# A change to a kernel

A Trainium2 kernel in Tile for eight cores. Each change is traced through the code before it is run; then its result is given, and at the end why.

## The inputs

From the reference program:

~~~python
kernel_name = 'mk_seq_preln_d1_jaxref_r8_125019'
_drawn_inputs = setup_float32
def setup_float32(seed: int=0):
    np.random.seed(seed)
    _w = jnp.asarray
    def _L0_attn_setup():
        import jax, jax.numpy as jnp
        import numpy as np
        B, S, HID = (1, 256, 512)
        NH, NKV = (32, 8)
        HD = HID // NH
        GROUPS = NH // NKV
        ROPE_THETA = 10000.0
        def _rope_cos_sin(seq_len, head_dim, dtype=jnp.float32):
            inv_freq = 1.0 / ROPE_THETA ** (jnp.arange(0, head_dim, 2, dtype=jnp.float32) / head_dim)
            t = jnp.arange(seq_len, dtype=jnp.float32)
            freqs = jnp.outer(t, inv_freq)
            emb = jnp.concatenate([freqs, freqs], axis=-1)
            return (jnp.cos(emb).astype(dtype), jnp.sin(emb).astype(dtype))
        def _rotate_half(x):
            x1, x2 = jnp.split(x, 2, axis=-1)
            return jnp.concatenate([-x2, x1], axis=-1)
        def _apply_rope(x, cos, sin):
            return x * cos[None, None] + _rotate_half(x) * sin[None, None]
        key = jax.random.key(0)
        k1, k2, k3, k4, k5 = jax.random.split(key, 5)
        return {'hidden_states': jax.random.normal(k1, (B, S, HID), jnp.float32), 'Wq': jax.random.normal(k2, (NH * HD, HID), jnp.float32) * 0.02, 'Wk': jax.random.normal(k3, (NKV * HD, HID), jnp.float32) * 0.02, 'Wv': jax.random.normal(k4, (NKV * HD, HID), jnp.float32) * 0.02, 'Wo': jax.random.normal(k5, (HID, NH * HD), jnp.float32) * 0.02}
    _L0_attn_in = _L0_attn_setup()
    def _L0_ffn_setup():
        import jax, jax.numpy as jnp
        import numpy as np
        HIDDEN = 512
        INTER = 1376
        key = jax.random.key(0)
        k0, k1, k2, k3 = jax.random.split(key, 4)
        scale_h = 1.0 / np.sqrt(HIDDEN)
        scale_i = 1.0 / np.sqrt(INTER)
        return {'x': jax.random.normal(k0, (4, 32, HIDDEN), dtype=jnp.float32), 'w_gate': jax.random.normal(k1, (INTER, HIDDEN), dtype=jnp.float32) * scale_h, 'w_up': jax.random.normal(k2, (INTER, HIDDEN), dtype=jnp.float32) * scale_h, 'w_down': jax.random.normal(k3, (HIDDEN, INTER), dtype=jnp.float32) * scale_i}
    _L0_ffn_in = _L0_ffn_setup()
    _d = {'L0_attn_hidden_states': _L0_attn_in['hidden_states'], 'L0_attn_Wq': _L0_attn_in['Wq'], 'L0_attn_Wk': _L0_attn_in['Wk'], 'L0_attn_Wv': _L0_attn_in['Wv'], 'L0_attn_Wo': _L0_attn_in['Wo'], 'L0_ffn_w_gate': _L0_ffn_in['w_gate'], 'L0_ffn_w_up': _L0_ffn_in['w_up'], 'L0_ffn_w_down': _L0_ffn_in['w_down']}
    _x0 = _d['L0_attn_hidden_states']
    _d['L0_attn_hidden_states'] = jax.random.normal(jax.random.fold_in(jax.random.key(0), 1), (2, 1024, 512), dtype=_x0.dtype)
    del _x0
    return _d
def setup_float32(seed=0):
    import zlib
    import numpy as np
    out = dict(_drawn_inputs(seed))
    spreads = {}
    factors = {'L0_attn_Wq': 8.0, 'L0_attn_Wk': 8.0, 'L0_attn_Wv': 2.691, 'L0_attn_Wo': 2.788}
    for name, (base, spread) in spreads.items():
        noise = np.random.default_rng([zlib.crc32(name.encode()), seed]).standard_normal(out[name].shape)
        drawn = base * np.exp(spread * noise) if base else spread * noise
        out[name] = jnp.asarray(drawn.astype(out[name].dtype))
    for name, factor in factors.items():
        out[name] = (out[name] * factor).astype(out[name].dtype)
    return out
def setup_inputs():
    return {k: jnp.asarray(v).astype(jnp.bfloat16) for k, v in setup_float32(0).items()}
~~~

## The kernel

This version passes the check below.

~~~python
from contextlib import ExitStack
import numpy as np
import ml_dtypes
from concourse import bass, mybir
from concourse.libnrt import PhysicalAddress, get_dma_mask_from_physical, logical_to_physical_core_id
F32 = mybir.dt.float32
BF = mybir.dt.bfloat16
FP = mybir.dt.float16
I32 = mybir.dt.int32
AF = mybir.ActivationFunctionType
OP = mybir.AluOpType
AX = mybir.AxisListType
NEG = -1.0e9
GUESS = 28.0
THRESH = 0.2495
GROUPS = [list(range(8))]
def input_shard_spec():
    return {"L0_attn_hidden_states": ("core_a", None, None)}
def _tables():
    inv = 1.0 / 10000.0 ** (np.arange(0, 16, 2, dtype=np.float32) / 16.0)
    t = np.arange(1024, dtype=np.float32)
    fr = np.outer(t, inv)
    cos = np.concatenate([np.cos(fr), np.cos(fr)], -1)
    sin = np.concatenate([-np.sin(fr), np.sin(fr)], -1)
    cs = np.stack([cos, sin], 1).astype(np.float16)
    kcs = np.ascontiguousarray(cs.reshape(8, 128, 2, 16).transpose(1, 2, 0, 3))
    qcs = np.ascontiguousarray(cs.reshape(2, 128, 4, 2, 16).transpose(2, 1, 3, 0, 4))
    v = np.arange(32)
    p = np.arange(128)
    L = np.zeros((4, 128, 128), np.float32)
    for i in range(4):
        m = (4 * v[:, None] + i < p[None]) & (p[None] <= 4 * v[:, None] + i + 4)
        L[i] = np.tile(np.where(m, NEG, 0.0), (4, 1))
    R = np.tile(np.where(v[:, None] >= v[None], 1.0, 0.0), (4, 1))
    tt = np.arange(128)
    kk = np.arange(512)
    M = np.stack([np.where(kk[None] <= 4 * tt[:, None] + i, 0.0, NEG) for i in range(4)])
    pos = 4 * tt[None] + np.arange(4)[:, None]
    sh = np.select([pos < 1, pos < 2, pos < 4, pos < 8, pos < 16, pos < 32], [0.0, 6.0, 11.0, 16.0, 20.0, 24.0], GUESS) / 8.0
    G = np.stack([sh, -sh], -1).astype(np.float32)
    bf = ml_dtypes.bfloat16
    return G, kcs, qcs, L.astype(bf), R.astype(bf), M.astype(bf), np.eye(128, dtype=np.float32)
def kernel(tc, ins, outs):
    nc = tc.nc
    x = ins["L0_attn_hidden_states"]
    wq, wk, wv, wo = (ins["L0_attn_W" + s] for s in "qkvo")
    wg, wu, wd = ins["L0_ffn_w_gate"], ins["L0_ffn_w_up"], ins["L0_ffn_w_down"]
    out = outs[0]
    pid = nc.partition_id()
    own = pid % 4
    G_h, kcs_h, qcs_h, L_h, R_h, M_h, eye = _tables()
    dram = lambda a, n: nc.inline_tensor(a, name=n)
    kcs_d, qcs_d = dram(kcs_h, "kcs_d"), dram(qcs_h, "qcs_d")
    G_d = dram(G_h, "G_d")
    L_d, R_d, M_d = dram(L_h, "L_d"), dram(R_h, "R_d"), dram(M_h, "M_d")
    eyef_d = dram(eye.astype(np.float16), "eyef_d")
    eyeb_d = dram(eye.astype(ml_dtypes.bfloat16), "eyeb_d")
    with ExitStack() as es:
        sb = es.enter_context(tc.sbuf_pool(name="sb", bufs=1))
        wk_ = es.enter_context(tc.sbuf_pool(name="wk", bufs=2))
        pp = es.enter_context(tc.sbuf_pool(name="pp", bufs=4))
        sps = es.enter_context(tc.psum_pool(name="sps", bufs=3))
        spo = es.enter_context(tc.psum_pool(name="spo", bufs=1))
        spm = es.enter_context(tc.psum_pool(name="spm", bufs=1))
        def wide(dt=F32):
            return sps.tile([128, 2, 512 if dt == F32 else 1024], dt, name="S", tag="S")
        def bank(shape, dt=F32, big=False):
            if big:
                return sps.tile(shape, dt, name="S", tag="S")
            return spm.tile(shape, dt, name="mp", tag="misc")
        xT = sb.tile([128, 4, 1024], BF, name="xT")
        wkvT = sb.tile([128, 4, 256], BF, name="wkvT")
        wqT = sb.tile([128, 4, 512], BF, name="wqT")
        woT = sb.tile([128, 4, 512], BF, name="woT")
        wgT = sb.tile([128, 4, 1376], BF, name="wgT")
        wuT = sb.tile([128, 4, 1376], BF, name="wuT")
        wdT = sb.tile([128, 11, 512], BF, name="wdT")
        xo = sb.tile([128, 2, 512], BF, name="xo")
        kcs = sb.tile([128, 2, 8, 16], FP, name="kcs")
        qcs = sb.tile([128, 2, 2, 16], FP, name="qcs")
        Lm = sb.tile([128, 128], BF, name="Lm")
        Rm = sb.tile([128, 32], BF, name="Rm")
        Mk = sb.tile([128, 512], BF, name="Mk")
        idf = sb.tile([128, 128], FP, name="idf")
        idb = sb.tile([128, 128], BF, name="idb")
        onesb = sb.tile([128, 128], BF, name="onesb")
        Gs = sb.tile([128, 2, 2], F32, name="Gs")
        mhalf = sb.tile([128, 4], F32, name="mhalf")
        x0 = x[0]
        xor = x0.rearrange("(c t four) h -> t c (four h)", c=2, four=4)[:, :, bass.ds(own * 512, 512)]
        nc.vector.memset(mhalf[:], -0.5)
        nc.vector.memset(Gs[:, 1, 0:1], GUESS / 8.0)
        nc.vector.memset(Gs[:, 1, 1:2], -GUESS / 8.0)
        hot = sb.tile([128, 512], BF, name="hot")
        junk = sb.tile([128, 4], F32, name="junk")
        nc.vector.memset(onesb[:], 1.0 / 512.0)
        nc.vector.memset(hot[:], 0.0)
        nc.sync.dma_start_transpose(wkvT[:, :, 0:128], wk[:, :])
        nc.sync.dma_start_transpose(wqT[:], wq[:, :])
        nc.sync.dma_start_transpose(xT[:, :, 0:512], x0[0:512, :])
        nc.sync.dma_start_transpose(wkvT[:, :, 128:256], wv[:, :])
        nc.sync.dma_start_transpose(xT[:, :, 512:1024], x0[512:1024, :])
        nc.sync.dma_start(Mk[:], M_d.rearrange("i t k -> t i k")[:, bass.ds(own, 1), :])
        nc.sync.dma_start(Lm[:], L_d.rearrange("i t k -> t i k")[:, bass.ds(own, 1), :])
        nc.sync.dma_start(Rm[:], R_d[:])
        nc.sync.dma_start(idb[:], eyeb_d[:])
        nc.sync.dma_start_transpose(woT[:], wo[:, :])
        nc.sync.dma_start_transpose(wgT[:], wg[:, :])
        nc.sync.dma_start_transpose(wuT[:], wu[:, :])
        nc.sync.dma_start_transpose(wdT[:, 0:10, :], wd[:, 0:1280])
        nc.sync.dma_start_transpose(wdT[:, 10:11, :], wd[:, 1248:1376])
        nc.scalar.dma_start(xo[:, 0:1, :], xor[:, 0:1, :])
        nc.gpsimd.dma_start(idf[:], eyef_d[:])
        nc.gpsimd.dma_start(qcs[:], qcs_d.rearrange("i t a c d -> t i (a c d)")[:, bass.ds(own, 1), :])
        nc.gpsimd.dma_start(kcs[:], kcs_d[:])
        nc.gpsimd.dma_start(xo[:, 1:2, :], xor[:, 1:2, :])
        nc.gpsimd.dma_start(Gs[:, 0:1, :], G_d.rearrange("i t k -> t i k")[:, bass.ds(own, 1), :])
        KT = [sb.tile([128, 2, 512], FP, name=f"KT{b}") for b in range(2)]
        V = [sb.tile([128, 4, 8, 32], BF, name=f"V{b}") for b in range(2)]
        ktok = [sb.tile([128, 4, 8, 32], FP, name=f"ktok{b}") for b in range(2)]
        qtok = [sb.tile([128, 32, 32], FP, name=f"qtok{c}") for c in range(2)]
        qsel = [sb.tile([128, 2, 4, 32], FP, name=f"qsel{c}") for c in range(2)]
        for b in range(2):
            nc.vector.memset(qtok[b][:, :, 16:32], 0.0)
            nc.vector.memset(qsel[b][:, :, :, 16:32], 0.0)
            nc.vector.memset(ktok[b][:, :, :, 17:32], 0.0)
            nc.vector.memset(ktok[b][:, :, :, 16:17], 32.0)
            nc.vector.memset(V[b][:, :, :, 17:32], 0.0)
            nc.vector.memset(V[b][:, :, :, 16:17], 1.0)
        class Stats:
            def __init__(self, n, name):
                self.n = n
                self.st = sb.tile([128, n, 6], F32, name=name + "_st")
                self.mv = sb.tile([128, n, 2], F32, name=name + "_mv")
                self.rs = sb.tile([128, n], F32, name=name + "_rs")
            def bn(self, k, src):
                nc.vector.bn_stats(self.st[:, k, :], src)
            def rstd(self):
                for k in range(self.n):
                    nc.vector.bn_aggr(self.mv[:, k, :], self.st[:, k, :])
                nc.vector.tensor_scalar(self.rs[:], self.mv[:, :, 1], 1e-5, None, OP.add)
                nc.gpsimd.tensor_tensor(self.rs[:], self.rs[:], mhalf[:, 0:self.n], OP.pow)
                return self
        wC = sb.tile([128, 4, 256], FP, name="wkvC")
        def centred(a, eng):
            cs = slice(128 * a, 128 * a + 128)
            mp = wide()
            for c in range(4):
                nc.tensor.matmul(mp[:, 0, 0:128], onesb[:], wkvT[:, c, cs], start=c == 0, stop=c == 3)
            yield
            mean = mp[:, 0, 0:128]
            if eng is nc.gpsimd:
                wm = sb.tile([128, 128], F32, name="wm")
                nc.scalar.copy(wm[:], mean)
                mean = wm[:]
            eng.tensor_tensor(wC[:, :, cs], wkvT[:, :, cs], mean.unsqueeze(1).to_broadcast([128, 4, 128]), OP.subtract)
        def kv_project(b, pv, a):
            cs = slice(128 * a, 128 * a + 128)
            for k in range(4):
                kt = 4 * b + k
                for c in range(4):
                    nc.tensor.matmul(pv[:, k, cs], xT[:, c, kt * 128:(kt + 1) * 128], wC[:, c, cs],
                                     start=c == 0 and k % 2 == 0 and a == 0, stop=c == 3, skip_group_check=True)
        kraws = [sb.tile([128, 4, 8, 16], FP, name=f"kraw{b}") for b in range(2)]
        kcss = [sb.tile([128, 2, 4, 16], FP, name=f"kcs{b}") for b in range(2)]
        def kv_rope(b, eng, lo, n):
            ks = slice(lo, lo + n)
            kraw = kraws[b]
            t1 = sb.tile([128, n, 8, 16], FP, name=f"kt1{b}{lo}")
            t2 = sb.tile([128, n, 8, 16], FP, name=f"kt2{b}{lo}")
            eng.tensor_tensor(t1[:], kraw[:, ks], kcss[b][:, 0, ks, :].unsqueeze(2).to_broadcast([128, n, 8, 16]), OP.mult)
            for d, s in ((slice(0, 8), slice(8, 16)), (slice(8, 16), slice(0, 8))):
                eng.tensor_tensor(t2[:, :, :, d], kraw[:, ks, :, s], kcss[b][:, 1, ks, d].unsqueeze(2).to_broadcast([128, n, 8, 8]), OP.mult)
            eng.tensor_tensor(ktok[b][:, ks, :, 0:16], t1[:], t2[:], OP.add)
        def k_transpose(b, tp):
            for h in range(2):
                for k in range(4):
                    nc.tensor.transpose(tp[:, h, k, :], ktok[b][:, k, 4 * h:4 * h + 4, :], idf[:])
        sq = [sb.tile([128, 4, 512], BF, name=f"xsq{b}") for b in range(2)]
        krs = [sb.tile([128, 4], F32, name=f"krs{b}") for b in range(2)]
        def square(b, c, eng):
            src = xT[:, c, 512 * b:512 * b + 512]
            if eng is nc.scalar:
                nc.scalar.activation(sq[b][:, c], src, AF.Square)
            else:
                eng.tensor_tensor(sq[b][:, c], src, src, OP.mult)
        def sums(b, a, st):
            for k in range(4):
                for c in range(4):
                    src = sq[b][:, c, k * 128:(k + 1) * 128] if a else xT[:, c, 512 * b + k * 128:512 * b + (k + 1) * 128]
                    nc.tensor.matmul(st[:, b, a, k:k + 1], src, onesb[:, 0:1], start=b == 0 and a == 0 and k == 0 and c == 0, stop=c == 3, skip_group_check=True)
        def krstd(b, st):
            m, rs = sb.tile([128, 4], F32, name=f"km{b}"), krs[b]
            nc.vector.tensor_copy(m[:], st[:, b, 0, :])
            yield
            nc.vector.tensor_tensor(m[:], m[:], m[:], OP.mult)
            yield
            nc.vector.scalar_tensor_tensor(rs[:], st[:, b, 1, :], 1e-5, m[:], OP.add, OP.subtract)
            nc.gpsimd.tensor_tensor(rs[:], rs[:], mhalf[:], OP.pow)
        def kscale(b, eng):
            eng.tensor_tensor(kcss[b][:], kcs[:, :, 4 * b:4 * b + 4, :], krs[b][:].unsqueeze(1).unsqueeze(3).to_broadcast([128, 2, 4, 16]), OP.mult)
        def v_out(b, pv):
            for k in range(4):
                nc.scalar.activation(V[b][:, k, :, 0:16], pv[:, k, 128:256].rearrange("p (g d) -> p g d", d=16), AF.Identity, scale=krs[b][:, k:k + 1])
        wq5 = wqT[:].rearrange("p k (h g j d) -> p k h j g d", h=2, g=4, j=4)
        def transpose4(src, dt, idt, name):
            tp = bank([128, 4, 128], dt)
            for k in range(4):
                nc.tensor.transpose(tp[:, k, :], src[:, k * 128:(k + 1) * 128], idt[:])
            t = wk_.tile([128, 4, 128], dt, name=name)
            nc.vector.tensor_copy(t[:], tp[:])
            yield
            return t
        def q_norm(c, st):
            xn = wk_.tile([128, 512], FP, name="xn")
            nc.vector.tensor_scalar(xn[:], xo[:, c, :], st.mv[:, 0, 0:1], st.rs[:, 0:1], OP.subtract, OP.mult)
            return xn
        def q_project(c, xnT):
            mp = bank([128, 32, 16], F32, True)
            for h in range(2):
                for k in range(4):
                    nc.tensor.matmul(mp[:, 16 * h:16 * h + 16, :].rearrange("p (j g) d -> p j g d", g=4), xnT[:, k, :], wq5[:, k, h],
                                     start=k == 0 and h == 0, stop=k == 3, skip_group_check=True)
            return mp
        def q_out(c, mp):
            qraw = wk_.tile([128, 32, 16], FP, name="qraw")
            sq = wk_.tile([128, 32, 16], F32, name="sq")
            nc.scalar.copy(qraw[:], mp[:])
            nc.scalar.activation(sq[:], mp[:], AF.Square)
            return qraw, sq
        def q_rope(c, qraw):
            q = qtok[c]
            t1 = wk_.tile([128, 32, 16], FP, name="qo1")
            t2 = wk_.tile([128, 32, 16], FP, name="qo2")
            nc.vector.tensor_tensor(t1[:], qraw[:], qcs[:, 0, c, :].unsqueeze(1).to_broadcast([128, 32, 16]), OP.mult)
            yield
            for d, s in ((slice(0, 8), slice(8, 16)), (slice(8, 16), slice(0, 8))):
                nc.vector.tensor_tensor(t2[:, :, d], qraw[:, :, s], qcs[:, 1, c, d].unsqueeze(1).to_broadcast([128, 32, 8]), OP.mult)
                yield
            nc.vector.tensor_tensor(q[:, :, 0:16], t1[:], t2[:], OP.add)
        def q_back(c, sq):
            q, big = qtok[c], c == 0
            n2 = wk_.tile([128, 32], F32, name="n2")
            top = wk_.tile([128, 1], F32, name="top")
            sel = wk_.tile([128, 32], F32, name="sel")
            qs = wk_.tile([128, 2, 4, 64], FP, name="qs")
            nc.vector.tensor_reduce(n2[:], sq[:], AX.X, OP.add)
            nc.vector.tensor_reduce(top[:], n2[:], AX.X, OP.max)
            yield
            nc.vector.scalar_tensor_tensor(qs[:].rearrange("p h j (g d) -> p (h j g) d", d=16), n2[:].unsqueeze(2).to_broadcast([128, 32, 16]), top[:],
                                           q[:, :, 0:16], OP.is_ge, OP.mult)
            nc.vector.tensor_tensor(qs[:, :, 0:2], qs[:, :, 0:2], qs[:, :, 2:4], OP.add)
            nc.vector.tensor_tensor(qsel[c][:, :, :, 0:16], qs[:, :, 0].rearrange("p h (g d) -> p h g d", d=16),
                                    qs[:, :, 1].rearrange("p h (g d) -> p h g d", d=16), OP.add)
            nc.vector.tensor_scalar(sel[:], n2[:], top[:], None, OP.is_ge)
            yield
            tp = bank([128, 2, 128], FP)
            for h in range(2):
                nc.tensor.transpose(tp[:, h, :], qsel[c][:, h], idf[:])
            pass
            qsT = wk_.tile([128, 2, 128], FP, name="qsT")
            nc.vector.tensor_copy(qsT[:], tp[:])
            yield
            mx = wk_.tile([128, 2], F32, name="smx")
            for kb in range(c + 1):
                if kb:
                    yield
                S = bank([128, 512], F32)
                for h in range(2):
                    nc.tensor.matmul(S[:], qsT[:, h, :], KT[kb][:, h, :], start=h == 0, stop=h == 1)
                if kb == c:
                    tr = wk_.tile([128, 512], BF, name="trash")
                    nc.vector.tensor_tensor_reduce(tr[:], S[:], Mk[:], 1.0, NEG * 4, OP.add, OP.max, mx[:, kb:kb + 1])
                else:
                    nc.vector.tensor_reduce(mx[:, kb:kb + 1], S[:], AX.X, OP.max)
            if c == 1:
                nc.vector.tensor_tensor(mx[:, 0:1], mx[:, 0:1], mx[:, 1:2], OP.max)
            nc.vector.tensor_scalar(mx[:, 0:1], mx[:, 0:1], -1.0 / 32.0, Gs[:, c, 0:1], OP.mult, OP.add)
            nc.vector.tensor_scalar(q[:, :, 16], sel[:], mx[:, 0:1], Gs[:, c, 1:2], OP.mult, OP.add)
            yield
            return (yield from q_transpose(c, False))
        def q_transpose(c, big):
            q = qtok[c]
            QT = wk_.tile([128, 2, 4, 128], FP, name="QT")
            tp = bank([128, 2, 4, 128], FP, big)
            for h in range(2):
                for j in range(4):
                    nc.tensor.transpose(tp[:, h, j, :], q[:, 16 * h + 4 * j:16 * h + 4 * j + 4, :], idf[:])
            for h in range(2):
                nc.vector.tensor_copy(QT[:, h], tp[:, h])
            yield
            return QT
        fl = sb.tile([128, 2, 2, 4, 4], F32, name="fl")
        def flag():
            mn = sb.tile([128, 1], BF, name="flm")
            bad = sb.tile([1, 1], I32, name="flb")
            nc.vector.tensor_reduce(mn[:], fl[:].rearrange("p c h j g -> p (c h j g)"), AX.X, OP.min)
            yield
            mp = bank([1, 1], F32, True)
            nc.tensor.matmul(mp[:], mn[:], onesb[:, 0:1], start=True, stop=True)
            nc.vector.tensor_scalar(bad[:], mp[:], THRESH, None, OP.is_lt)
            return nc.values_load(bad[0:1, 0:1], min_val=0, max_val=1)
        def true_max(c):
            q = qtok[c]
            nc.vector.memset(q[:, :, 16:17], 0.0)
            QT = run(q_transpose(c, True))
            ml = sb.tile([128, c + 1, 32], F32, name=f"ml{c}")
            for hd in range(32):
                h, j, gg = hd // 16, hd // 4 % 4, hd % 4
                r = slice(32 * gg, 32 * gg + 32)
                for kb in range(c + 1):
                    S = bank([128, 512], F32, True)
                    nc.tensor.matmul(S[:], QT[r, h, j, :], KT[kb][r, h, :], start=True, stop=True, tile_position=(32 * gg, 0), skip_group_check=True)
                    tr = wk_.tile([128, 512], BF, name="trash")
                    if kb == c:
                        nc.vector.tensor_tensor_reduce(tr[:], S[:], Mk[:], 1.0, NEG * 4, OP.add, OP.max, ml[:, kb, hd:hd + 1])
                    else:
                        nc.vector.tensor_reduce(ml[:, kb, hd:hd + 1], S[:], AX.X, OP.max)
            if c == 1:
                nc.vector.tensor_tensor(ml[:, 0, :], ml[:, 0, :], ml[:, 1, :], OP.max)
            nc.vector.tensor_scalar(q[:, :, 16], ml[:, 0, :], -1.0 / 32.0, None, OP.mult)
            return run(q_transpose(c, True))
        class Attention:
            def __init__(self, c, QT, checked=True):
                self.c, self.QT, self.checked = c, QT, checked
                self.A = wk_.tile([128, 32, 16], FP, name="A")
                self.P = {}
                self.rounds = [(h, kt) for h in range(2) for kt in range(4 * c + 4)]
            def W(self, kt):
                return 128 - max(0, 32 * (kt - 4 * self.c))
            def scores(self, h, kt, warm=False):
                W, QT = self.W(kt), self.QT
                diag = kt >= 4 * self.c
                S2 = [wide() for _ in range(2)]
                if warm:
                    nc.tensor.matmul(S2[0][:, 0, :], onesb[:], hot[:], start=True, stop=True, skip_group_check=True)
                for m in range(2 if diag else 1):
                    for gg in range(4):
                        r = slice(32 * gg, 32 * gg + 32)
                        Sv = S2[gg // 2][:, gg % 2, 0:4 * W].rearrange("p (j w) -> p j w", w=W)
                        if m == 0:
                            nc.tensor.matmul(Sv, KT[kt // 4][r, h, (kt % 4) * 128:(kt % 4 + 1) * 128], QT[r, h, :, 128 - W:128],
                                             start=True, stop=not diag, tile_position=(32 * gg, 0), skip_group_check=True)
                        else:
                            nc.tensor.matmul(Sv[:, :, 0:32], Lm[r, :], Rm[r, :].unsqueeze(1).to_broadcast([32, 4, 32]),
                                             start=False, stop=True, tile_position=(32 * gg, 0), skip_group_check=True)
                P = pp.tile([128, 4, 512], BF, name="P")
                self.P[h, kt] = P
                for gp in range(2):
                    nc.scalar.activation(P[:, 2 * gp:2 * gp + 2, 0:4 * W], S2[gp][:, :, 0:4 * W], AF.Exp, scale=0.25)
            def values(self, h, kt):
                W = self.W(kt)
                if kt == 0:
                    self.O = spo.tile([128, 4, 128], F32, name="O")
                P = self.P.pop((h, kt))
                last = kt == 4 * self.c + 3
                for gg in range(4):
                    nc.tensor.matmul(self.O[32 * gg:32 * gg + 32, :, 128 - W:128], V[kt // 4][:, kt % 4, 4 * h + gg, :],
                                     P[:, gg, 0:4 * W].rearrange("p (j w) -> p j w", w=W),
                                     start=kt == 0, stop=last, tile_position=(0, 32 * gg), skip_group_check=True)
                if last:
                    self.Os = wk_.tile([128, 4, 128], BF, name="Os")
                    nc.vector.tensor_copy(self.Os[:], self.O[:])
                    return self.normalise(h, self.Os, self.checked)
            def normalise(self, h, Os, checked=True):
                tp = bank([128, 4, 4, 32], BF)
                for j in range(4):
                    nc.tensor.transpose(tp[:, j, :, :], Os[:, j, :], idb[:])
                pass
                rl = wk_.tile([128, 4, 4], F32, name="rl")
                nc.vector.reciprocal(rl[:], tp[:, :, :, 16])
                if checked:
                    t = wk_.tile([128, 4, 4], F32, name="rlc")
                    nc.gpsimd.tensor_scalar(t[:], rl[:], 1.0e26, None, OP.is_le)
                    nc.gpsimd.tensor_scalar(fl[:, self.c, h], rl[:], 1.0e-30, None, OP.is_ge)
                    nc.gpsimd.tensor_tensor(fl[:, self.c, h], fl[:, self.c, h], t[:], OP.mult)
                nc.vector.tensor_tensor(self.A[:, 16 * h:16 * h + 16, :].rearrange("p (g j) d -> p j g d", j=4),
                                        tp[:, :, :, 0:16], rl[:].unsqueeze(3).to_broadcast([128, 4, 4, 16]), OP.mult)
                yield
        ys = [Stats(1, f"sy{c}") for c in range(2)]
        def rest(c, A, yo, tail):
            y = sb.tile([128, 512], F32, name=f"y{c}")
            yn = sb.tile([128, 512], FP, name=f"yn{c}")
            yield from rest_a(c, A, y, yn, tail)
            yield
            yield from rest_b(c, y, yn, yo, tail)
        def rest_a(c, A, y, yn, tail):
            AT = yield from transpose4(A[:].rearrange("p h d -> p (h d)"), FP, idf, "AT")
            mp = bank([128, 512], F32, tail)
            if tail:
                nc.tensor.matmul(mp[:], idb[:], xo[:, c, :], start=True, stop=False)
            for k in range(4):
                nc.tensor.matmul(mp[:], AT[:, k, :], woT[:, k, :], start=k == 0 and not tail, stop=k == 3)
            st = ys[c]
            if tail:
                yield
                st.bn(0, mp[:])
                nc.scalar.copy(y[:], mp[:])
            else:
                nc.vector.tensor_tensor(y[:], mp[:], xo[:, c, :], OP.add)
                st.bn(0, y[:])
            mv, rs = st.rstd().mv, st.rs
            nc.vector.tensor_scalar(yn[:], y[:], mv[:, 0, 0:1], rs[:, 0:1], OP.subtract, OP.mult)
            yield
        def rest_b(c, y, yn, yo, tail):
            ynT = yield from transpose4(yn, FP, idf, "ynT")
            hT = wk_.tile([128, 11, 128], BF, name="hT")
            if not tail:
                nc.vector.memset(wdT[0:32, 10, :], 0.0)
            def gate_up(t0, n):
                busy[0] = True
                if tail:
                    S = wide()
                    gp, up = (S[:, i, 0:n * 128].rearrange("p (m t) -> p m t", t=128) for i in range(2))
                else:
                    S = bank([128, 4, 128])
                    gp, up = S[:, 0:n], S[:, 2:2 + n]
                for w, ps in ((wgT, gp), (wuT, up)):
                    for m in range(n):
                        s = 1248 if t0 + m == 10 else (t0 + m) * 128
                        for k in range(4):
                            nc.tensor.matmul(ps[:, m, :], w[:, k, s:s + 128], ynT[:, k, :],
                                             start=k == 0 and m == 0 and (tail or w is wgT), stop=k == 3, skip_group_check=True)
                return n, gp, up
            def act(t0, n, gp, up):
                th = wk_.tile([128, 4, 128], BF, name="th")
                nc.scalar.activation(th[:, 0:n, :], gp, AF.Tanh, scale=0.5 if tail else 1.0)
                if tail:
                    a = wk_.tile([128, 4, 128], BF, name="sgb")
                    u = wk_.tile([128, 4, 128], BF, name="sgu")
                    nc.scalar.activation(u[:, 0:n, :], up, AF.Copy, scale=0.5)
                    nc.vector.scalar_tensor_tensor(a[:, 0:n, :], th[:, 0:n, :], 1.0, gp, OP.add, OP.mult)
                    nc.vector.tensor_tensor(hT[:, t0:t0 + n, :], a[:, 0:n, :], u[:, 0:n, :], OP.mult)
                else:
                    a = wk_.tile([128, 4, 128], BF, name="sgb")
                    nc.vector.scalar_tensor_tensor(a[:, 0:n, :], th[:, 0:n, :], 1.0, gp, OP.add, OP.mult)
                    nc.vector.tensor_tensor(hT[:, t0:t0 + n, :], a[:, 0:n, :], up, OP.mult)
            if tail:
                parts = [(t0, gate_up(t0, n)) for t0, n in ((0, 4), (4, 4), (8, 2), (10, 1))]
                for t0, p in parts:
                    act(t0, *p)
                for h in range(2):
                    mp = bank([128, 256], F32, h == 1)
                    hs = slice(256 * h, 256 * h + 256)
                    for m in range(11):
                        nc.tensor.matmul(mp[:], hT[:, m, :], wdT[:, m, hs], start=m == 0, stop=m == 10)
                    nc.vector.tensor_tensor(yo[c][:, hs], mp[:], y[:, hs], OP.add)
                    yield
                return
            else:
                last = None
                for t0 in range(0, 11, 2):
                    n, gp, up = gate_up(t0, min(2, 11 - t0))
                    gu = wk_.tile([128, 2, 2, 128], BF, name="gu")
                    nc.vector.tensor_scalar(gu[:, 0, 0:n], gp, 0.5, None, OP.mult)
                    nc.vector.tensor_copy(gu[:, 1, 0:n], up)
                    if last:
                        act(*last)
                    last = (t0, n, gu[:, 0, 0:n], gu[:, 1, 0:n])
                    yield
                act(*last)
                yield
            mp = bank([128, 512], F32, True)
            for m in range(11):
                nc.tensor.matmul(mp[:], hT[:, m, :], wdT[:, m, :], start=m == 0, stop=m == 10)
                if m % 3 == 2 or m == 10:
                    yield
            nc.vector.tensor_tensor(yo[c][:], mp[:], y[:], OP.add)
        yo = [sb.tile([128, 512], BF, name=f"yo{c}") for c in range(2)]
        rc = [sb.tile([128, 8, 512], BF, name=f"rc{c}") for c in range(2)]
        def send(cc, c, hs, k):
            dv = out.rearrange("b (c t i) h -> c t b i h", c=2, i=4)[c]
            for arm in tc.SwitchCoreId([mybir.EngineType.Pool, mybir.EngineType.SP], n=128):
                base = arm.logical - arm.logical % 8
                me = arm.logical % 8
                phys = [logical_to_physical_core_id(base + r, 0, trn_type="TRN2") for r in range(8)]
                masks = [get_dma_mask_from_physical(phys[r], phys[0]) for r in range(8)]
                if me:
                    pa = PhysicalAddress.from_phys(phys[0])
                    cc.remote_dma(rc[c][:, me, hs], yo[c][:, hs], remote_sem=cc.sems[k], pid=pa.pnc, routing_id=pa.rid, dma_engine_mask=masks[me])
                else:
                    cc.wait_entry_barrier(synchronizes=[rc[c][:, :, hs]])
                    nc.sync.dma_start(out=dv[:, 0, 0, hs], in_=yo[c][:, hs])
                    cc.wait_inc(cc.sems[k], sum(bin(masks[r]).count("1") for r in range(1, 8)), acquire=[rc[c][:, :, hs]])
                    nc.sync.dma_start(out=dv[:, 0, 1:4, hs], in_=rc[c][:, 1:4, hs])
                    nc.sync.dma_start(out=dv[:, 1, :, hs], in_=rc[c][:, 4:8, hs])
        def run(g):
            while True:
                try:
                    next(g)
                except StopIteration as e:
                    return e.value
        class Filler:
            def __init__(self):
                self.q, self.out, self.urgent, self.held = [], {}, [], None
            def add(self, key, g):
                self.q.append((key, g))
            def step(self):
                if not self.q and not self.urgent:
                    return False
                if self.urgent and not self.held:
                    self.q.insert(0, (None, self.urgent.pop(0)))
                key, g = self.q[0]
                try:
                    self.held = next(g)
                except StopIteration as e:
                    self.out[key] = e.value
                    self.q.pop(0)
                    self.held = None
                return True
            def drain(self):
                while self.step():
                    pass
        ENG = {mybir.EngineType.PE, mybir.EngineType.Activation, mybir.EngineType.DVE, mybir.EngineType.Pool}
        def heat(n):
            warm = spo.tile([128, 512], F32, name="O")
            for _ in range(n):
                nc.tensor.matmul(warm[:], onesb[:], hot[:], start=True, stop=True, skip_group_check=True)
        sx0, sx1 = Stats(1, "sx0"), Stats(1, "sx1")
        def side1(qb):
            tp = bank([128, 2, 4, 128], FP)
            k_transpose(1, tp)
            nc.vector.tensor_copy(KT[1][:], tp[:].rearrange("p h k t -> p h (k t)"))
            yield
            return (yield from qb)
        es.enter_context(tc.manual_schedule(engines=ENG))
        if True:
            heat(8)
            nc.scalar.activation(junk[:], mhalf[:], AF.Exp)
            sx0.bn(0, xo[:, 0, :])
            sx0.rstd()
            w = centred(0, nc.vector)
            next(w)
            run(w)
            xn0 = q_norm(0, sx0)
            heat(2)
            xnT0 = run(transpose4(xn0, FP, idf, "xnT"))
            heat(1)
            mp0 = q_project(0, xnT0)
            sx1.bn(0, xo[:, 1, :])
            sx1.rstd()
            qraw0, sq0 = q_out(0, mp0)
            xn1 = q_norm(1, sx1)
            for c in range(3):
                square(0, c, nc.vector)
            square(0, 3, nc.scalar)
            heat(2)
            pv0 = wide()[:].rearrange("p a (b n) -> p (a b) n", n=256)
            kv_project(0, pv0, 0)
            nc.scalar.copy(kraws[0][:].rearrange("p k g d -> p k (g d)"), pv0[:, :, 0:128])
            st = spo.tile([128, 2, 2, 4], F32, name="O")
            sums(0, 0, st)
            sums(0, 1, st)
            w = centred(1, nc.gpsimd)
            next(w)
            tp1 = bank([128, 4, 128], FP)
            for k in range(4):
                nc.tensor.transpose(tp1[:, k, :], xn1[:, k * 128:(k + 1) * 128], idf[:])
            run(w)
            xnT1 = wk_.tile([128, 4, 128], FP, name="xnT")
            nc.scalar.copy(xnT1[:], tp1[:])
            qr, ks = q_rope(0, qraw0), krstd(0, st)
            next(qr)
            next(ks)
            next(qr)
            next(ks)
            next(qr)
            run(ks)
            run(qr)
            pv1 = wide()[:].rearrange("p a (b n) -> p (a b) n", n=256)
            kv_project(1, pv1, 0)
            sums(1, 0, st)
            kv_project(0, pv0, 1)
            for c in range(4):
                square(1, c, nc.scalar)
            nc.scalar.copy(kraws[1][:].rearrange("p k g d -> p k (g d)"), pv1[:, :, 0:128])
            qb = q_back(0, sq0)
            next(qb)
            kscale(0, nc.vector)
            kv_rope(0, nc.gpsimd, 0, 1)
            kv_rope(0, nc.vector, 1, 3)
            next(qb)
            v_out(0, pv0)
            sums(1, 1, st)
            mp1 = q_project(1, xnT1)
            ks = krstd(1, st)
            next(ks)
            next(ks)
            run(ks)
            kscale(1, nc.gpsimd)
            kv_rope(1, nc.gpsimd, 0, 4)
            tp = sps.tile([128, 2, 4, 128], FP, name="S", tag="S")
            k_transpose(0, tp)
            qraw1, sq1 = q_out(1, mp1)
            nc.scalar.copy(KT[0][:, 0], tp[:, 0].rearrange("p k t -> p (k t)"))
            nc.vector.tensor_copy(KT[0][:, 1], tp[:, 1].rearrange("p k t -> p (k t)"))
            next(qb)
            qr = q_rope(1, qraw1)
            next(qr)
            next(qr)
            next(qb)
            kv_project(1, pv1, 1)
            run(qr)
            QT0 = run(qb)
            v_out(1, pv1)
            qb1 = q_back(1, sq1)
            next(qb1)
            next(qb1)
        fill = Filler()
        busy = [False]
        lag = []
        def values():
            att, h, kt = lag.pop(0)
            return att.values(h, kt)
        def attend(att, fill):
            for h, kt in att.rounds:
                att.scores(h, kt, att.c == 1 and not busy[0])
                busy[0] = False
                lag.append((att, h, kt))
                g = values() if len(lag) > 2 else None
                fill.step()
                if g is not None:
                    fill.urgent.append(g)
        att0 = Attention(0, QT0)
        fill.add("QT1", side1(qb1))
        attend(att0, fill)
        while "QT1" not in fill.out:
            fill.step()
        with ExitStack() as es2:
            if True:
                nc.vector.memset(rc[0][0:1, 0, 0:1], 0.0)
                cc = es2.enter_context(tc.collective(replica_groups=GROUPS, shared_outs=[rc[0][:], rc[1][:]], sems=3))
                att1 = Attention(1, fill.out["QT1"])
                def side0():
                    yield
                    yield
                    yield from rest(0, att0.A, yo, False)
                fill.add("r0", side0())
                attend(att1, fill)
                while lag:
                    g1 = values()
                fill.step()
                run(g1)
                fill.step()
                y = sb.tile([128, 512], F32, name="y1")
                yn = sb.tile([128, 512], FP, name="yn1")
                ra = rest_a(1, att1.A, y, yn, True)
                ld = flag()
                next(ld)
                next(ra)
                tc.mark_branch_hint_location("slow", hint="LikelyTaken")
                bad = run(ld)
                next(ra)
                fill.step()
                heat(8)
                run(ra)
                fill.drain()
                with tc.If(bad, preferred_fallthrough_block=True, label="slow"):
                    for c in range(2):
                        att = Attention(c, true_max(c), False)
                        for rd in att.rounds:
                            att.scores(*rd)
                            g = att.values(*rd)
                            if g is not None:
                                run(g)
                        if c == 0:
                            run(rest(0, att.A, yo, False))
                        else:
                            run(rest_a(1, att.A, y, yn, False))
                rb = rest_b(1, y, yn, yo, True)
                next(rb)
                send(cc, 0, slice(0, 512), 0)
                next(rb)
                send(cc, 1, slice(0, 256), 1)
                run(rb)
                send(cc, 1, slice(256, 512), 2)
~~~

## The check

Each version is built for the chip and then run in the instruction-level simulator with its race detector on. The run must end, and the outputs must be finite and agree with the reference within bounds. A version can fail by a data race, a semaphore race, a deadlock, NaN or inf, wrong values, a read of memory that it has not written, or a refusal by the build. The simulator fills memory that was never written with NaN and refuses most reads of bytes that still belong to an earlier tile. Tile gives a tile its slot at its first write; tiles of one tag take their slots in the order in which the code first writes them, while other ready work may be reordered; a deadlock over slots is found when the kernel is built.

## Change 1, to the kernel above

~~~diff
--- before.py
+++ after.py
@@ -153,10 +153,11 @@
                 wm = sb.tile([128, 128], F32, name="wm")
                 nc.scalar.copy(wm[:], mean)
                 mean = wm[:]
+                yield
             eng.tensor_tensor(wC[:, :, cs], wkvT[:, :, cs], mean.unsqueeze(1).to_broadcast([128, 4, 128]), OP.subtract)
-        def kv_project(b, pv, a):
+        def kv_project(b, pv, a, tiles=range(4)):
             cs = slice(128 * a, 128 * a + 128)
-            for k in range(4):
+            for k in tiles:
                 kt = 4 * b + k
                 for c in range(4):
                     nc.tensor.matmul(pv[:, k, cs], xT[:, c, kt * 128:(kt + 1) * 128], wC[:, c, cs],
@@ -203,12 +204,12 @@
             for k in range(4):
                 nc.scalar.activation(V[b][:, k, :, 0:16], pv[:, k, 128:256].rearrange("p (g d) -> p g d", d=16), AF.Identity, scale=krs[b][:, k:k + 1])
         wq5 = wqT[:].rearrange("p k (h g j d) -> p k h j g d", h=2, g=4, j=4)
-        def transpose4(src, dt, idt, name):
+        def transpose4(src, dt, idt, name, eng=None):
             tp = bank([128, 4, 128], dt)
             for k in range(4):
                 nc.tensor.transpose(tp[:, k, :], src[:, k * 128:(k + 1) * 128], idt[:])
             t = wk_.tile([128, 4, 128], dt, name=name)
-            nc.vector.tensor_copy(t[:], tp[:])
+            (eng or nc.vector.tensor_copy)(t[:], tp[:])
             yield
             return t
         def q_norm(c, st):
@@ -222,11 +223,12 @@
                     nc.tensor.matmul(mp[:, 16 * h:16 * h + 16, :].rearrange("p (j g) d -> p j g d", g=4), xnT[:, k, :], wq5[:, k, h],
                                      start=k == 0 and h == 0, stop=k == 3, skip_group_check=True)
             return mp
-        def q_out(c, mp):
+        def q_out(c, mp, both=True):
             qraw = wk_.tile([128, 32, 16], FP, name="qraw")
             sq = wk_.tile([128, 32, 16], F32, name="sq")
             nc.scalar.copy(qraw[:], mp[:])
-            nc.scalar.activation(sq[:], mp[:], AF.Square)
+            if both:
+                nc.scalar.activation(sq[:], mp[:], AF.Square)
             return qraw, sq
         def q_rope(c, qraw):
             q = qtok[c]
@@ -299,6 +301,7 @@
             mp = bank([1, 1], F32, True)
             nc.tensor.matmul(mp[:], mn[:], onesb[:, 0:1], start=True, stop=True)
             nc.vector.tensor_scalar(bad[:], mp[:], THRESH, None, OP.is_lt)
+            yield
             return nc.values_load(bad[0:1, 0:1], min_val=0, max_val=1)
         def true_max(c):
             q = qtok[c]
@@ -328,11 +331,11 @@
                 self.rounds = [(h, kt) for h in range(2) for kt in range(4 * c + 4)]
             def W(self, kt):
                 return 128 - max(0, 32 * (kt - 4 * self.c))
-            def scores(self, h, kt, warm=False):
+            def scores(self, h, kt, warm=0):
                 W, QT = self.W(kt), self.QT
                 diag = kt >= 4 * self.c
                 S2 = [wide() for _ in range(2)]
-                if warm:
+                for _ in range(warm):
                     nc.tensor.matmul(S2[0][:, 0, :], onesb[:], hot[:], start=True, stop=True, skip_group_check=True)
                 for m in range(2 if diag else 1):
                     for gg in range(4):
@@ -360,7 +363,10 @@
                                      start=kt == 0, stop=last, tile_position=(0, 32 * gg), skip_group_check=True)
                 if last:
                     self.Os = wk_.tile([128, 4, 128], BF, name="Os")
-                    nc.vector.tensor_copy(self.Os[:], self.O[:])
+                    if self.c == 1 and h == 1:
+                        nc.scalar.copy(self.Os[:], self.O[:])
+                    else:
+                        nc.vector.tensor_copy(self.Os[:], self.O[:])
                     return self.normalise(h, self.Os, self.checked)
             def normalise(self, h, Os, checked=True):
                 tp = bank([128, 4, 4, 32], BF)
@@ -383,6 +389,8 @@
             yn = sb.tile([128, 512], FP, name=f"yn{c}")
             yield from rest_a(c, A, y, yn, tail)
             yield
+            if not tail:
+                yield
             yield from rest_b(c, y, yn, yo, tail)
         def rest_a(c, A, y, yn, tail):
             AT = yield from transpose4(A[:].rearrange("p h d -> p (h d)"), FP, idf, "AT")
@@ -396,14 +404,18 @@
                 yield
                 st.bn(0, mp[:])
                 nc.scalar.copy(y[:], mp[:])
+                st.rstd()
+                yield
             else:
                 nc.vector.tensor_tensor(y[:], mp[:], xo[:, c, :], OP.add)
                 st.bn(0, y[:])
-            mv, rs = st.rstd().mv, st.rs
+            if not tail:
+                st.rstd()
+            mv, rs = st.mv, st.rs
             nc.vector.tensor_scalar(yn[:], y[:], mv[:, 0, 0:1], rs[:, 0:1], OP.subtract, OP.mult)
             yield
         def rest_b(c, y, yn, yo, tail):
-            ynT = yield from transpose4(yn, FP, idf, "ynT")
+            ynT = yield from transpose4(yn, FP, idf, "ynT", nc.scalar.copy if tail else None)
             hT = wk_.tile([128, 11, 128], BF, name="hT")
             if not tail:
                 nc.vector.memset(wdT[0:32, 10, :], 0.0)
@@ -463,7 +475,7 @@
             mp = bank([128, 512], F32, True)
             for m in range(11):
                 nc.tensor.matmul(mp[:], hT[:, m, :], wdT[:, m, :], start=m == 0, stop=m == 10)
-                if m % 3 == 2 or m == 10:
+                if m in (3, 6, 8, 10):
                     yield
             nc.vector.tensor_tensor(yo[c][:], mp[:], y[:], OP.add)
         yo = [sb.tile([128, 512], BF, name=f"yo{c}") for c in range(2)]
@@ -512,12 +524,16 @@
                 while self.step():
                     pass
         ENG = {mybir.EngineType.PE, mybir.EngineType.Activation, mybir.EngineType.DVE, mybir.EngineType.Pool}
-        def heat(n):
-            warm = spo.tile([128, 512], F32, name="O")
+        def heat(n, big=False):
+            warm = bank([128, 512], F32, True) if big else spo.tile([128, 512], F32, name="O")
             for _ in range(n):
                 nc.tensor.matmul(warm[:], onesb[:], hot[:], start=True, stop=True, skip_group_check=True)
         sx0, sx1 = Stats(1, "sx0"), Stats(1, "sx1")
         def side1(qb):
+            next(qb)
+            yield
+            next(qb)
+            yield
             tp = bank([128, 2, 4, 128], FP)
             k_transpose(1, tp)
             nc.vector.tensor_copy(KT[1][:], tp[:].rearrange("p h k t -> p h (k t)"))
@@ -556,7 +572,7 @@
             tp1 = bank([128, 4, 128], FP)
             for k in range(4):
                 nc.tensor.transpose(tp1[:, k, :], xn1[:, k * 128:(k + 1) * 128], idf[:])
-            run(w)
+            wm = next(w)
             xnT1 = wk_.tile([128, 4, 128], FP, name="xnT")
             nc.scalar.copy(xnT1[:], tp1[:])
             qr, ks = q_rope(0, qraw0), krstd(0, st)
@@ -567,39 +583,42 @@
             next(qr)
             run(ks)
             run(qr)
+            run(w)
             pv1 = wide()[:].rearrange("p a (b n) -> p (a b) n", n=256)
             kv_project(1, pv1, 0)
             sums(1, 0, st)
-            kv_project(0, pv0, 1)
+            mp1 = q_project(1, xnT1)
             for c in range(4):
                 square(1, c, nc.scalar)
             nc.scalar.copy(kraws[1][:].rearrange("p k g d -> p k (g d)"), pv1[:, :, 0:128])
             qb = q_back(0, sq0)
             next(qb)
             kscale(0, nc.vector)
-            kv_rope(0, nc.gpsimd, 0, 1)
-            kv_rope(0, nc.vector, 1, 3)
+            kv_rope(0, nc.vector, 0, 4)
             next(qb)
+            qraw1, sq1 = q_out(1, mp1, False)
+            tp = sps.tile([128, 2, 4, 128], FP, name="S", tag="S")
+            k_transpose(0, tp)
+            nc.scalar.copy(KT[0][:, 0], tp[:, 0].rearrange("p k t -> p (k t)"))
+            nc.vector.tensor_copy(KT[0][:, 1], tp[:, 1].rearrange("p k t -> p (k t)"))
+            nc.scalar.activation(sq1[:], mp1[:], AF.Square)
+            kv_project(0, pv0, 1, (0, 1))
+            next(qb)
+            kv_project(0, pv0, 1, (2, 3))
             v_out(0, pv0)
+            qr = q_rope(1, qraw1)
+            next(qr)
+            next(qr)
+            next(qb)
             sums(1, 1, st)
-            mp1 = q_project(1, xnT1)
+            kv_project(1, pv1, 1)
             ks = krstd(1, st)
             next(ks)
+            next(qr)
             next(ks)
             run(ks)
             kscale(1, nc.gpsimd)
             kv_rope(1, nc.gpsimd, 0, 4)
-            tp = sps.tile([128, 2, 4, 128], FP, name="S", tag="S")
-            k_transpose(0, tp)
-            qraw1, sq1 = q_out(1, mp1)
-            nc.scalar.copy(KT[0][:, 0], tp[:, 0].rearrange("p k t -> p (k t)"))
-            nc.vector.tensor_copy(KT[0][:, 1], tp[:, 1].rearrange("p k t -> p (k t)"))
-            next(qb)
-            qr = q_rope(1, qraw1)
-            next(qr)
-            next(qr)
-            next(qb)
-            kv_project(1, pv1, 1)
             run(qr)
             QT0 = run(qb)
             v_out(1, pv1)
@@ -614,7 +633,7 @@
             return att.values(h, kt)
         def attend(att, fill):
             for h, kt in att.rounds:
-                att.scores(h, kt, att.c == 1 and not busy[0])
+                att.scores(h, kt, 0 if busy[0] else 2 if att.c else 1)
                 busy[0] = False
                 lag.append((att, h, kt))
                 g = values() if len(lag) > 2 else None
@@ -639,6 +658,7 @@
                 attend(att1, fill)
                 while lag:
                     g1 = values()
+                heat(1, True)
                 fill.step()
                 run(g1)
                 fill.step()
@@ -649,12 +669,15 @@
                 next(ld)
                 next(ra)
                 tc.mark_branch_hint_location("slow", hint="LikelyTaken")
-                bad = run(ld)
+                next(ld)
+                fill.step()
                 next(ra)
                 fill.step()
-                heat(8)
+                bad = run(ld)
+                heat(8, True)
+                next(ra)
+                fill.drain()
                 run(ra)
-                fill.drain()
                 with tc.If(bad, preferred_fallthrough_block=True, label="slow"):
                     for c in range(2):
                         att = Attention(c, true_max(c), False)
~~~

### Trace

1. Hunks in order.
 - `centred`: a second `yield` on the gpsimd path, after the copy into `wm`.
 - `kv_project`: a `tiles` argument.
 - `transpose4`: an `eng` argument for the PSUM copy.
 - `q_out`: `both=False` leaves out the Square that reads `mp`.
 - `flag`: a second yield before `values_load`.
 - `scores`: `warm` is a count.
 - `values`: for c=1, h=1 the copy of `O` goes to ScalarE.
 - `rest`, `rest_a`: more yields; `rstd` moved within the tail branch.
 - `rest_b`: ScalarE copies `ynT` in the tail; the yields in the down projection move.
 - `heat`: may use tag `S`.
 - `side1`: two `next(qb)` before the KT[1] transpose.
 - Prologue: `mp1` earlier, `tp` before `v_out(0, pv0)`, `pv0` second half split, Square of `mp1` delayed. Tags `S`, `misc`, `O`.
 - `attend`, epilogue: warm counts and a new step order.

2. Generator `centred(1, nc.gpsimd)`. `next(w)` issues the four matmuls; `wm = next(w)` issues `nc.scalar.copy(wm[:], mean)`; `run(w)` issues the subtraction. That precedes `kv_project(0, pv0, 1, (0, 1))`, the first read of `wC[:, :, 128:256]`. `centred(0, nc.vector)` has only the first yield, so `next`, `run` still finish it. The outer name `wm` receives None and is not read. Closed.

3. Does `side1` advance `qb1` too far? The lines after `v_out(1, pv1)` still hold `next(qb1)` twice. For c=1, `q_back` yields after `top` (1), after `sel` (2), after `qsT` (3), at the top of kb=1 (4), after the write of `q[:, :, 16]` (5), and in `q_transpose` (6). The prologue uses 1 and 2; `side1` moves to 3 and then 4, which runs kb=0 and reads only KT[0]. KT[1] is then written, and `yield from qb` begins at kb=1, which reads it. Each `misc` bank is read out before the yield that follows it. Closed.

4. `q_back(0)`: two `next` calls, then the KT[0] copies, then `next` (qsT) and `next` (kb=0, which reads KT[0]), then `run(qb)`. The write of KT[0] is issued first. `q_rope(1)` has three yields and gets three `next` and a `run`; `krstd(1)` has two and gets two and a `run`. Closed as to data order.

5. Accumulation bits in `pv0`. `start=` is true only with a==0 and k even, so k=0 and k=2 each clear their own bank (k pairs of 256 fp32 fill 2 KiB). The a=1 halves use columns whose bits are still clear and overwrite them, as the Trainium skill's PSUM page describes for later groups in disjoint columns. Splitting k into (0, 1) and (2, 3) changes nothing there.

6. Slots of tag `S`. `sps` has `bufs=3`; the largest tile is `[128, 2, 512]` F32, 4 KiB, two banks. Six banks, plus one for `spo` and one for `spm`, make eight; there is no fourth slot. First writes in the prologue: `centred(0)`, `mp0`, `pv0`, `centred(1)`, `pv1`, `mp1`, `tp`. `centred(0)` ends with the subtraction and `mp0` with `q_out(0, mp0)`. `centred(1)` ends with the `wm` copy. So `pv1` and `mp1` obtain slots, beside `pv0`.

7. Question: which slot does `tp` get? At `k_transpose(0, tp)`:
 - `pv0` is still to be written by `kv_project(0, pv0, 1, (0, 1))` and `(2, 3)` and read by `v_out(0, pv0)`, all later in the text.
 - `pv1` is still to be written by `kv_project(1, pv1, 1)` and read by `v_out(1, pv1)`.
 - `mp1` was read by `nc.scalar.copy(qraw[:], mp[:])` in `q_out(1, mp1, False)`, but `nc.scalar.activation(sq1[:], mp1[:], AF.Square)` comes after the KT[0] copies.

 So three tiles are live and `tp` is the fourth. The old order had `v_out(0, pv0)` ahead of `mp1`, and the whole of `q_out` ahead of the KT[0] copies; at most `pv1`, `mp1` and `tp` were needed together.

8. Can one of the three be freed without `tp`? For `pv0` and `pv1` the remaining matmuls stand behind `k_transpose(0, tp)` on TensorE. For `mp1` the remaining reader is the Square, which stands behind `nc.scalar.copy(KT[0][:, 0], tp[:, 0]...)` on ScalarE, and that copy reads `tp`. The block is inside `tc.manual_schedule(engines=ENG)`, and ENG names PE, Activation, DVE and Pool. With those engines kept in written order the cycle is: transpose into `tp` waits for a slot; the slot of `mp1` waits for Square; Square waits behind the copy; the copy waits for the transpose. `pv0` and `pv1` give no way out.

9. Could the Square be hoisted? It needs only `mp1`, so a scheduler free to choose ready work on ScalarE would run it first and free the slot. The Trainium skill says that the ScalarE queue is strict FIFO, so no reordering happens on the chip; only the builder could do it. The printed code places heating matmuls and generator steps by hand under `manual_schedule`, which fits a kept order and leaves the hoist unlikely, though the body of that call is not printed.

10. The remaining places. `flag` now takes `next`, `next`, `run`, matching two yields. `rest_a` in the tail has four yields: three `next` calls and then `run(ra)`; `st.bn` and the ScalarE copy of `mp` fall in the third. Around it the `S` tiles are the accumulator of `rest_b(0)`, `mp` of `rest_a` and that of `heat`, at most three at once. `rstd` precedes the use of `st.mv` and `st.rs` in both branches.

11. New operands: `nc.scalar.copy` from PSUM into the SBUF tiles `Os` and `ynT` is a permitted ScalarE read. The `warm` matmuls write `S2[0][:, 0, :]`, which the scores overwrite with `start=True` afterwards. In the slow path `warm` is 0. `m in (3, 6, 8, 10)` only moves yields. All close.

12. Weighing. Data order, accumulation bits and generator counts hold. The fault met first is the slot cycle of steps 7 and 8: four tiles of tag `S` are needed at once in three slots, and the only early release is a Square written behind a reader of the fourth tile. It depends on no timing if written order is kept, and it would be found when the kernel is built. The doubt left is whether the builder may hoist the Square. The forecast is a deadlock over slots.

Verdict before the run: it deadlocks (chance of passing: 17 in 100).

### Result

The version deadlocked.

~~~text
concourse.bass_interp.DeadlockException: Deadlock detected!
Tile S_418 (needed by I-419, InstMatmult from kernel.py::179) is waiting for a slot of tag 'S' (without tag= or offset=, a tile's tag is its name) of pool 'sps' (bufs=3); all of that tag's slots are held by S_274, S_351, S_384.
If the tiles on a line above must be live at the same time, raise bufs= for their tag or give some of them another tag.
Core 0, ins I-420, InstMatmult from kernel.py::179 deadlocked waiting for instruction I-419, InstMatmult from kernel.py::179 to start in instruction I-420
Core 0, ins I-421, InstMatmult from kernel.py::179 deadlocked waiting for instruction I-420, InstMatmult from kernel.py::179 to start in instruction I-421
Core 0, ins I-423, InstMatmult from kernel.py::179 deadlocked waiting for instruction I-421, InstMatmult from kernels/tile_own_7
~~~

## Trying a fix

Steps 7 and 8 found it: `S_418` is the prologue's `tp`, first written in `k_transpose(0, tp)`; holders `S_274`, `S_351`, `S_384` are `pv0`, `pv1`, `mp1`. A repair can supply a fourth place; the idle `misc` bank keeps the delayed Square and the split projection.

~~~diff
--- before.py
+++ after.py
@@ -598,5 +598,5 @@
             next(qb)
             qraw1, sq1 = q_out(1, mp1, False)
-            tp = sps.tile([128, 2, 4, 128], FP, name="S", tag="S")
+            tp = bank([128, 2, 4, 128], FP)
             k_transpose(0, tp)
             nc.scalar.copy(KT[0][:, 0], tp[:, 0].rearrange("p k t -> p (k t)"))
~~~

The tile is 2 KiB per partition, one bank, as in `side1`. The earlier `misc` tile, `tp1`, is copied to `xnT1` before it; the next comes with the third `next(qb)`, after both KT[0] copies, which wait only for earlier work. Tag `S` then needs three slots here. The epilogue recounts to at most three as well. The risk left is a fault that the build's early stop hid, in the new yields or heating tiles; none was found, so a pass is likely. Chance of passing: 87 in 100.

The patched version passed the check.

The run confirms that one bank outside tag `S` is enough; the patched version was not run on a chip. The patch cures the fault and keeps the change's order of instructions. It gives up an overlap: the `qsT` transposes of `q_back(0)`, also in tag `misc` (bufs=1), now wait for both KT[0] copies. The epilogue's count holds in this run. The code shows no other place to mend.

## Why change 1 failed

The rule is the message's: with every slot of a tag held, a tile's first write waits for a holder's last use. Where engines keep written order, that last use must not queue behind the waiting tile.

In the first kernel `v_out(0, pv0)` stood before `mp1`, and both reads of `mp1` before the KT[0] copies, which left `pv1`, `mp1` and `tp` for three slots.

On a chip. The build stops while the instructions are being ordered, so no program exists and nothing reaches a chip.

The trace in hindsight. The forecast was right. Steps 7 and 8 decided it.

Step 10 is false in its list: "the `S` tiles are the accumulator of `rest_b(0)`, `mp` of `rest_a` and that of `heat`". `flag` also makes one there, `mp = bank([1, 1], F32, True)`; `tensor_scalar` reads it before the `next(ra)` that makes the `mp` of `rest_a`, so the maximum of three stands.

Step 1 leaves out the `kv_rope` calls merged into `kv_rope(0, nc.vector, 0, 4)`.

Step 11 says too much of the `warm` matmuls: where `W` is below 128 the scores overwrite only the columns `0:4 * W` of `S2[0][:, 0, :]`. That is harmless, since the Exp reads no others.

Step 9 rested on the unprinted body of `manual_schedule`; the message settles that the Square was not moved ahead. The patched version leaves the Square where the change put it and passes, so its place after the KT[0] copies is harmless once `tp` needs no slot of tag `S`.

To carry over. When a change in a hand-ordered block moves a tile's first write earlier or another tile's last use later, list every tile of that tag still to be used at that point, the new one included, and compare the count with bufs. Where the count is larger, check that some holder's last use queues neither behind the new tile's first write nor behind an instruction that waits for that write, and that it needs, directly or through other instructions, no result of work queued behind either.
